# A change to a kernel

A Trainium2 kernel in raw Bass. Each change is traced through the code before it is run; then its result is given, and at the end why.

## The inputs

From the reference program:

~~~python
kernel_name = 'mk_lm_tower_d1_tok_ids512_r4_c87c1f'
~~~

The reference program's inputs, by name, type and shape:

~~~text
x: int32 [2, 2048]
L0_tok_W: float32 [128, 50257]
L0_tok_b: float32 [128]
L0_attn_w_qkv: float32 [128, 384]
L0_attn_w_out: float32 [128, 128]
L0_attn_b_out: float32 [128]
L0_attn_norm_g: float32 [1, 8, 1, 1]
L0_attn_norm_b: float32 [1, 8, 1, 1]
L0_ffn_ln_g: float32 [128]
L0_ffn_ln_b: float32 [128]
L0_ffn_Wq: float32 [128, 128]
L0_ffn_Wk: float32 [128, 128]
L0_ffn_Wv: float32 [128, 128]
L0_ffn_Wo: float32 [128, 128]
L0_ffn_qn_g: float32 [64]
L0_ffn_kn_g: float32 [64]
L0_ffn_gate_W: float32 [128, 8]
L0_ffn_gate_b: float32 [8]
L0_ffn_W1: float32 [8, 128, 512]
L0_ffn_b1: float32 [8, 512]
L0_ffn_W2: float32 [8, 512, 128]
L0_ffn_b2: float32 [8, 128]
~~~

## The kernel

This version passes the check below. Parts that the changes do not touch are left out, as marked.

~~~python
from contextlib import ExitStack
import numpy as np
import concourse.bass as bass
from concourse import mybir
F32 = mybir.dt.float32
F16 = mybir.dt.float16
I32 = mybir.dt.int32
ALU = mybir.AluOpType
ACT = mybir.ActivationFunctionType
AX = mybir.AxisListType.X
P = 128
B, N, D = 2, 2048, 128
NT = N // P
T = B * NT
HA, DA = 8, 16
HS, DS = 2, 64
# ... lines 17 to 19 left out
CH = 512
# ... lines 21 to 25 left out
VW = 2 * DS + 1
# ... lines 27 to 33 left out
def tower(nc, ids, emb_rows, consts, consts16, rows, cols, w_qkv, w_out, w_sm, w_o, w_gate, w12_rows, b2, out):
    with ExitStack() as ctx:
# ... lines 36 to 60 left out
        v16 = sb("v16", [P, T, HS, VW], F16)
# ... lines 62 to 116 left out
        qk2 = sb("qk2", [P, B, 4 * DS])
        ss = sb("ss", [P, 2, 3, B * 4])
        qkn = sb("qkn", [P, B, 4 * DS])
        mx = sb("mx", [P, 2, 4, NQ, HS])
        mpad = sb("mpad", [P, 4, HS, DS], F16)
# ... lines 122 to 128 left out
        phi = late(PR * CH // 2, F16).rearrange("p (i t) -> p i t", t=CH)
        plo = late(PR * CH // 2, F16).rearrange("p (i t) -> p i t", t=CH)
        oT, y32 = late(CH), late(CH)
        qm = late(CH, F16).rearrange("p (i t) -> p i t", t=CH)
        rl = sb("rl", [P, HS, 4])
        och = sb("och", [P, 4, D])
        gt = sb("gt", [P, 2, 4, E])
        gl = sb("gl", [P, 3, 4])
        gT = sb("gT", [E, CH])
        sqf = sq[:].rearrange("p b h j -> p (b h j)")
        stage = [sqf[:, 0:512], sqf[:, 512:1024]]
        scaled = [x2_all[:].rearrange("p i b d -> p (i b d)"), hxT_all[:].rearrange("p i b t -> p (i b t)")]
        hid = cst[:, C_POS:C_POS + 4 * CH].rearrange("p (u t) -> p u t", u=4)
        hhi = sqf[:, 0:2 * CH].bitcast(F16).rearrange("p (u t) -> p u t", u=4)
        hlo = sqf[:, 2 * CH:4 * CH].bitcast(F16).rearrange("p (u t) -> p u t", u=4)
        gs = sb("gs", [P, B * NQ, 4, E])
        ps = ctx.enter_context(nc.psum_tensor("ps", [P, 8, 512], F32))
        names = """load_c load_a load_w load_s load_stage load_stage1 whigh_ready wlow_ready setup stats veps
            rstd hb_ready xn_ready xnT_ps xn0_sb xsT_sb x0_link qkT_ps qkT_sb qkv_ps qkv_sb dt_ps
            dt_sb sq_act sq_dve state_ps sgc_ready sg_ready x_ps var_ready r_ready gr_ready grmu_ready coef ao_ready aoT_ps
            aoT_sb pr_ps h1_ready attn0 attnT0_ps attnT0_sb front_link core_link direct_link pos_ready stats2
            st2_link agg2 rr_ready x2_ready x2T_ps hxT_sb qkv2_ps sqqk ss_ready rn_ready qkn_ready
            vhi_ready vlo_ready qkd_ps hi_ready lo_ready sm_ps sm_used max_link mneg mrow_ps mrow_sb s_ps
            p_ready plo_pool plo_dve pv_done o_link o_used oT_ps oT_sb y_ps yhi_ready ylo_ready
            lg_ps lg_link lg_ready eg_ready gate_ready gT_ps gT_sb b2_ps h2_ready hid_ps hid_ready hhi_ready
            hlo_even hlo_odd l2_link x_sb v_link ao_link w2_done eo_used stored"""
# ... lines 155 to 160 stand in the diff
        QB = [1, 6]
        RING = 4
        HBANK = [0, 1, 2, 3]
        EBANK = [4, 6]
# ... lines 165 to 171 stand in the diff
            sp.dma_start(idx[:], ids).then_inc(S["load_c"], 16)
            sp.dma_start(row[:], rows).then_inc(S["load_a"], 16)
            sp.dma_start(cst[:, 0:C_POS + 2 * D], consts[:, 0:C_POS + 2 * D]).then_inc(S["load_a"], 16)
            sp.dma_start(wqkv[:].rearrange("p a d -> p (a d)"), w_qkv).then_inc(S["load_w"], 16)
            sp.dma_start(cst[:, C_POS + 2 * D:], consts[:, C_POS + 2 * D:]).then_inc(S["load_w"], 16)
            sp.dma_start(col[:], cols).then_inc(S["load_w"], 16)
            sp.dma_start(wout[:], w_out).then_inc(S["load_w"], 16)
            sp.dma_start(wsm[:], w_sm).then_inc(S["load_s"], 16)
            sp.dma_start(c16[:], consts16).then_inc(S["load_s"], 16)
            sp.dma_start(wo[:], w_o).then_inc(S["load_s"], 16)
            sp.dma_start(wgate[:], w_gate).then_inc(S["load_s"], 16)
            sp.dma_start(b2s[:], b2).then_inc(S["load_s"], 16)
            sp.wait_ge(S["var_ready"], 1)
            for n in range(2):
                sp.dma_start(stage[n], w12_rows[:, n * 512:(n + 1) * 512]).then_inc(S[STAGED[n]], 16)
            for n in range(2, NPIECE):
                sp.wait_ge(S["wlow_ready"], n - 1)
                sp.dma_start(stage[n % 2], w12_rows[:, n * 512:(n + 1) * 512]).then_inc(S[STAGED[n % 2]], 16)
            for m in range(B * NQ):
                c, b = m // B, m % B
                sp.wait_ge(S["eo_used"], (m + 1) * E * 4 + 8)
# ... lines 193 to 197 left out
        def _(pool):
# ... lines 199 to 237 left out
            def weights_low(n):
                piece = w12[:, 4 * n:4 * n + 4]
                pool.wait_ge(S["whigh_ready"], n + 1)
                g.tensor_tensor(piece[:, :, 1, :], scaled[n % 2].rearrange("p (w d) -> p w d", d=D),
                                piece[:, :, 0, :], ALU.subtract).then_inc(S["wlow_ready"], 1)
            front(0, 0)
            gather(4, 6)
            for i in range(2):
                g.memset(kv[i][:, :, :, 2 * DA:2 * DA + 1], 1.0).then_inc(S["setup"], 1)
                g.memset(kv[i][:, :, :, 2 * DA + 1:], 0.0).then_inc(S["setup"], 1)
            g.memset(sg[:], 0.0).then_inc(S["setup"], 1)
            front(1, 1)
            g.memset(v16[:, :, :, DS:DS + 1], 1.0).then_inc(S["setup"], 1)
            g.memset(mpad[:], 0.0).then_inc(S["setup"], 1)
            pool.wait_ge(S["setup"], 10)
            pool.wait_ge(S["load_a"], 32)
            out_bias(0)
            out_bias(1)
            gather(6, 16)
            coefs(0)
            state_add(0)
            front(2, 0)
            def step_a(c, nxt, more=2, tail=True):
                if tail:
                    coefs(c - 1)
                state_add(c)
                if more >= 2:
# ... lines 265 to 274 stand in the diff
                    step_a(c + u, 1 - u)
            def both_norms(c):
                par = c % 2
                pool.wait_ge(S["stats2"], c + 1)
                g.tensor_tensor(rr[par][:, 1], rr[par][:, 0], mhalf[:, 0:B], ALU.pow).then_inc(S["rr_ready"], 1)
            def l2_factors(c):
                par = c % 2
                pool.wait_ge(S["ss_ready"], c + 1)
                g.tensor_tensor(ss[:, par, 1], ss[:, par, 0], l2_eps, ALU.add).then_inc(S["l2_link"], 1)
                pool.wait_ge(S["l2_link"], c + 1)
# ... lines 285 to 290 stand in the diff
            coefs(NT - 2)
            both_norms(2)
            l2_factors(0)
            for c in range(NT):
                if c + 1 < NT:
                    l2_factors(c + 1)
                if c + 3 < NT:
                    both_norms(c + 3)
                if c == 0:
                    coefs(NT - 1)
            def low_y(m):
                pool.wait_ge(S["yhi_ready"], m + 1)
                g.tensor_tensor(ylo[:, m * CH:(m + 1) * CH], y32, yhi[:, m * CH:(m + 1) * CH],
                                ALU.subtract).then_inc(S["ylo_ready"], 1)
            for s in range(NSTEP + LAG):
                for i in (2 * s, 2 * s + 1):
                    if s < NSTEP and on_pool(i):
                        lo = STEPS[s][2] * P
                        pool.wait_ge(S["p_ready"], i + 1)
                        if i >= PR:
# ... lines 311 to 316 stand in the diff
            low_y(LAST)
        @block.scalar
        def _(act):
            a = nc.scalar
            def shifted(c, par, first=False):
                act.wait_ge(S["xnT_ps"], c + 1)
                a.copy(xnT[par].rearrange("p b t -> p (b t)"), ps[:, 0, 0:B * P]).then_inc(S["xn0_sb"], 1)
                if first:
                    act.wait_ge(S["x0_link"], 2)
                for b in range(B):
                    last = a.activation(xsT[par][:, b], ps[:, 0, b * P:(b + 1) * P], ACT.Identity, bias=x0[:, b:b + 1])
                last.then_inc(S["xsT_sb"], 1)
            def queries_keys(c, par, first=False):
                act.wait_ge(S["qkT_ps"], c + 1)
                if not first:
                    a.copy(kT[par].rearrange("p b t -> p (b t)"), ps[:, 1, B * P:])
                spread = ps[:, 1, B * P:] if first else ps[:, 1, 0:B * P]
                for z in range(4):
                    a.activation(qv[par][:, z].rearrange("p b t -> p (b t)"), spread,
                                 ACT.Copy, scale=cst[:, C_ROW + z:C_ROW + z + 1])
# ... lines 337 to 358 left out
            def weights_high(n):
                act.wait_ge(S[STAGED[n % 2]], 16 * (n // 2 + 1))
                a.activation(w12[:, 4 * n:4 * n + 4, 0, :], stage[n % 2].rearrange("p (w d) -> p w d", d=D),
                             ACT.Copy, scale=WS)
                a.activation(scaled[n % 2], stage[n % 2], ACT.Copy, scale=WS).then_inc(S["whigh_ready"], 1)
# ... lines 364 to 383 left out
            for b in range(B):
                sums_out(0, 0, b, first=True)
            def step_a(c, nxt, more=True, read=True):
                cur = 1 - nxt
                if more:
                    shifted(c + 1, nxt)
                    queries_keys(c + 1, nxt)
                    rows_out(c + 1, nxt, 0)
                sums_out(c, cur, 0, read=read)
                ao_out(c - 1)
                if more:
                    rows_out(c + 1, nxt, 1)
                sums_out(c, cur, 1, read=read)
                for n in WAT[c]:
                    weights_high(n)
            step_a(1, 0, read=False)
            for c in range(2, NT - 2, 2):
                for u in range(2):
                    step_a(c + u, 1 - u)
            step_a(NT - 2, 1)
# ... lines 404 to 410 stand in the diff
            def squares(c):
                q = QB[c % 2]
                act.wait_ge(S["qkv2_ps"], c + 1)
                if c:
                    act.wait_ge(S["ss_ready"], c)
                a.activation(qk2[:], ps[:, q:q + B, 0:2 * D], ACT.Square).then_inc(S["sqqk"], 1)
                a.copy(v16[:, 2 * c:2 * c + B, :, 0:DS],
                       ps[:, q:q + B, 2 * D:3 * D].rearrange("p b (h d) -> p b h d", h=HS)).then_inc(S["vhi_ready"], 1)
            def high_qk(c):
                act.wait_ge(S["qkd_ps"], c + 1)
                bank = t_bank(c)
                a.activation(chunk(qh, c), ps[:, bank, 0:2 * P].rearrange("p (b t) -> p b t", b=B),
                             ACT.Copy, scale=qkg8[:])
                a.activation(chunk(kh, c), ps[:, bank, 2 * P:].rearrange("p (b t) -> p b t", b=B),
                             ACT.Copy, scale=col[:, K_KG:K_KG + 1]).then_inc(S["hi_ready"], 1)
            normed_T(0)
            squares(0)
            for b in range(B):
# ... lines 429 to 442 stand in the diff
                act.wait_ge(S["mrow_ps"], it + 1)
                a.copy(qm[:, it % 2], ps[:, row_bank(it), :]).then_inc(S["mrow_sb"], 1)
            def out_part(m, j):
                if j == 1:
                    act.wait_ge(S["oT_ps"], m + 1)
                    a.copy(oT, ps[:, 5, :]).then_inc(S["oT_sb"], 1)
                if j == 2:
                    act.wait_ge(S["y_ps"], m + 1)
                    if m:
                        act.wait_ge(S["ylo_ready"], m)
                    a.copy(y32, ps[:, 5, :])
                    a.copy(yhi[:, m * CH:(m + 1) * CH], ps[:, 5, :]).then_inc(S["yhi_ready"], 1)
                if j == 3:
                    act.wait_ge(S["lg_ready"], m + 1)
                    a.activation(gt[:, 1], gt[:, 0], ACT.Exp).then_inc(S["eg_ready"], 1)
# ... lines 458 to 464 stand in the diff
                    lo = STEPS[s][2] * P
                    for i in (2 * s, 2 * s + 1):
                        act.wait_ge(S["s_ps"], s + 1)
                        if i >= QR:
                            act.wait_ge(S[low_sem(i - QR)], low_count(i - QR))
                        if i >= PR:
                            act.wait_ge(S["pv_done"], i - PR + 1)
                        a.activation(p32[:, i % QR, lo:], ps[:, i % 3, lo:], ACT.Exp)
                        a.activation(phi[:, i % PR, lo:], ps[:, i % 3, lo:], ACT.Exp).then_inc(S["p_ready"], 1)
                        if s in RAT and i == 2 * s:
# ... lines 475 to 480 stand in the diff
            a.preload_act_table(ACT.Gelu_apprx_tanh)
            for n in range(NEXP):
                for f in range(FT):
                    k = n % E * FT + f
                    act.wait_ge(S["hid_ps"], n * FT + f + 1)
                    act.wait_ge(S["hlo_even" if f % 2 == 0 else "hlo_odd"], 2 * n + f // 2 + 1)
                    a.activation(hid[:, f], ps[:, HBANK[f], :], ACT.Gelu_apprx_tanh,
                                 bias=col[:, K_B1 + k:K_B1 + k + 1], scale=1.0 / WS).then_inc(S["hid_ready"], 1)
                    if n * FT + f in ACT_AT:
                        out_part(LAST, ACT_AT.index(n * FT + f) + 1)
        @block.vector
        def _(dve):
            v = nc.vector
            for i, (name, size) in enumerate([("hid_ready", RING), ("w2_done", RING), ("hlo_even", 2), ("hlo_odd", 2),
                                              ("eo_used", 8)]):
                v.memset(credit[:, i:i + 1], 0.0).then_inc(S[name], size)
            def token_bias(c0, c1):
                v.tensor_tensor(pos[:, c0:c1], pos[:, c0:c1], row[:, R_TB:R_TB + D].unsqueeze(1).to_broadcast([P, c1 - c0, D]),
                                ALU.add).then_inc(S["pos_ready"], 1)
            dve.wait_ge(S["load_a"], 32)
# ... lines 501 to 547 left out
            v.tensor_scalar(qkg8[:], col[:, K_QG:K_QG + 1], float(DS) ** 0.5, None, ALU.mult).then_inc(S["pos_ready"], 1)
# ... lines 549 to 657 left out
            def sum_squares(c):
                dve.wait_ge(S["sqqk"], c + 1)
                v.tensor_reduce(ss[:, c % 2, 0], qk2[:].rearrange("p b (g e) -> p (b g) e", e=DS), AX, ALU.add
                                ).then_inc(S["ss_ready"], 1)
            def low_v(c):
                q = QB[c % 2]
                dve.wait_ge(S["vhi_ready"], c + 1)
                v.tensor_tensor(v16[:, 2 * c:2 * c + B, :, DS + 1:],
                                ps[:, q:q + B, 2 * D:3 * D].rearrange("p b (h e) -> p b h e", h=HS),
                                v16[:, 2 * c:2 * c + B, :, 0:DS], ALU.subtract).then_inc(S["vlo_ready"], 1)
            def unit_qk(c):
                q = QB[c % 2]
                dve.wait_ge(S["rn_ready"], c + 1)
                if c:
                    dve.wait_ge(S["qkd_ps"], c)
                v.tensor_tensor(qkn[:].rearrange("p b (g e) -> p b g e", e=DS),
                                ps[:, q:q + B, 0:4 * DS].rearrange("p b (g e) -> p b g e", e=DS),
                                ss[:, c % 2, 2].rearrange("p (b g) -> p b g", b=B).unsqueeze(3)
                                .to_broadcast([P, B, 4, DS]), ALU.mult).then_inc(S["qkn_ready"], 1)
            def low_qk(c):
                bank = t_bank(c)
                dve.wait_ge(S["hi_ready"], c + 1)
                v.scalar_tensor_tensor(chunk(ql, c), ps[:, bank, 0:2 * P].rearrange("p (b t) -> p b t", b=B),
                                       qkg8[:], chunk(qh, c), ALU.mult, ALU.subtract)
                v.scalar_tensor_tensor(chunk(kl, c), ps[:, bank, 2 * P:].rearrange("p (b t) -> p b t", b=B),
                                       col[:, K_KG:K_KG + 1], chunk(kh, c), ALU.mult, ALU.subtract
                                       ).then_inc(S["lo_ready"], 1)
            masked(NT - 2, 0)
            variances(NT - 3, 1)
            state_out(NT - 2, 0)
            dve.wait_ge(S["h1_ready"], NT - 3)
            stats2(0)
            two_norms(0)
            masked(NT - 2, 1)
            state_out(NT - 2, 1)
            outputs(NT - 3, 1)
            stats2(1)
            two_norms(1)
# ... lines 696 to 702 stand in the diff
            normed2(1)
            stats2(2)
            two_norms(2)
            h1_out(NT - 2)
            sum_squares(0)
            low_v(0)
            def row_max(it, r, kb, w, k, heads):
                dve.wait_ge(S["sm_ps"], k + 1)
                if it >= 2 and (r, kb) == (0, 0):
                    dve.wait_ge(S["mneg"], it - 1)
                if len(heads) == 1:
                    v.tensor_reduce(mx[:, it % 2, r, kb, heads[0]:heads[0] + 1], ps[:, 5, 0:w], AX, ALU.max).then_inc(S["sm_used"], 1)
                else:
                    v.tensor_reduce(mx[:, it % 2, r, kb], ps[:, 3:5, 0:w], AX, ALU.max).then_inc(S["sm_used"], 1)
                c = ITEMS[it][0]
                if (r, kb, heads[-1]) == (3, c, HS - 1):
                    dve.wait_ge(S["sm_used"], k + 1)
                    if it:
                        dve.wait_ge(S["mrow_ps"], it)
                    v.tensor_reduce(mpad[:, :, :, 0], mx[:, it % 2, :, 0:c + 1].rearrange("p r k h -> p r h k"), AX, ALU.max
                                    ).then_inc(S["mneg"], 1)
            def single_max(i):
# ... lines 725 to 735 stand in the diff
                    low_qk(c - 1)
                if c == 3:
                    h1_out(NT - 1)
                if c + 3 < NT:
                    if c + 3 >= NT - 2:
                        dve.wait_ge(S["h1_ready"], c + 4)
                    stats2(c + 3)
                    two_norms(c + 3)
                if c + 1 < NT:
                    low_v(c + 1)
                if c == 0:
                    variances(NT - 1, 1)
                if c == 1:
# ... lines 749 to 756 stand in the diff
                if j == 3:
                    lg = ps[:, 5, 0:4 * E].rearrange("p (r e) -> p r e", e=E)
                    dve.wait_ge(S["lg_ps"], m + 1)
                    v.tensor_reduce(gl[:, 0], lg, AX, ALU.max).then_inc(S["lg_link"], 1)
                    dve.wait_ge(S["lg_link"], 3 * m + 1)
                    v.tensor_tensor(gt[:, 0], lg, gl[:, 0].unsqueeze(2).to_broadcast([P, 4, E]), ALU.subtract
                                    ).then_inc(S["lg_ready"], 1)
                if j == 4:
                    dve.wait_ge(S["eg_ready"], m + 1)
                    v.tensor_reduce(gl[:, 1], gt[:, 1], AX, ALU.add).then_inc(S["lg_link"], 1)
                    dve.wait_ge(S["lg_link"], 3 * m + 2)
                    v.reciprocal(gl[:, 2], gl[:, 1]).then_inc(S["lg_link"], 1)
                    dve.wait_ge(S["lg_link"], 3 * m + 3)
                    v.scalar_tensor_tensor(gs[:, m], gt[:, 1], 1.0 / WS, gl[:, 2].unsqueeze(2).to_broadcast([P, 4, E]),
                                           ALU.mult, ALU.mult).then_inc(S["gate_ready"], 1)
                if j == 5:
                    dve.wait_ge(S["b2_ps"], m + 1)
                    hc = h_all[:, ds(8 * (m // 2) + m % 2, 4, step=2), :]
                    v.tensor_tensor(hc, ps[:, 5, :].rearrange("p (r d) -> p r d", r=4), hc, ALU.add
                                    ).then_inc(S["h2_ready"], 1)
            def head_out(it):
                dve.wait_ge(S["pv_done"], 2 * (FIRST + [NSTEP])[it + 1])
                if it:
                    dve.wait_ge(S["oT_ps"], it)
                o = ps[:, 6:8, 0:4 * (DS + 1)].rearrange("p h (r e) -> p h r e", r=4)
                v.reciprocal(rl[:], o[:, :, :, DS]).then_inc(S["o_link"], 1)
                dve.wait_ge(S["o_link"], it + 1)
                v.tensor_tensor(och[:].rearrange("p r (h d) -> p h r d", h=HS), o[:, :, :, 0:DS],
                                rl[:].unsqueeze(3).to_broadcast([P, HS, 4, DS]), ALU.mult).then_inc(S["o_used"], 1)
            for s in range(NSTEP + LAG + 8):
                if s == 0:
                    unit_qk(NT - 1)
                    low_qk(NT - 2)
                for part in MSLOT.get(s, ())[:1]:
                    row_max(*part, (0, 1))
# ... lines 792 to 796 left out
                for i in (2 * s, 2 * s + 1):
                    if s < NSTEP and not on_pool(i):
                        lo = STEPS[s][2] * P
                        dve.wait_ge(S["p_ready"], i + 1)
                        if i >= PR:
                            dve.wait_ge(S["pv_done"], i - PR + 1)
                        v.tensor_tensor(plo[:, i % PR, lo:], p32[:, i % QR, lo:], phi[:, i % PR, lo:], ALU.subtract
                                        ).then_inc(S["plo_dve"], 1)
                for part in MSLOT.get(s, ())[1:]:
                    row_max(*part, (0, 1))
                for m in range(LAST):
                    if s - YAT[m] in DVE_Y:
                        out_part(m, DVE_Y.index(s - YAT[m]) + 3)
            dve.wait_ge(S["wlow_ready"], NPIECE)
# ... lines 811 to 832 left out
            for n in range(NEXP):
                for f in range(FT):
                    halves(n, f)
                    if n * FT + f in DVE_AT:
                        out_part(LAST, DVE_AT.index(n * FT + f) + 3)
# ... lines 838 to 840 left out
        def _(pe):
            t_ = nc.tensor
            def mm(o, l, r, start=True, stop=True):
                return t_.matmul(o, l, r, start=start, stop=stop, skip_group_check=True)
# ... lines 845 to 852 left out
            def project(c, par, first=False):
# ... lines 854 to 856 left out
                mm(ps[:, 1, 0:B * P], wqkv[:, 0], xnT[par].rearrange("p b t -> p (b t)"))
                mm(ps[:, 1, B * P:], wqkv[:, 1], xsT[par].rearrange("p b t -> p (b t)")).then_inc(S["qkT_ps"], 1)
            def project_rows(c, par, b, first=False):
                if not (first and b == 0):
                    pe.wait_ge(S["qkv_sb"], 2 * c + b)
                mm(ps[:, 2, 0:D], xnT[par][:, b], wqkv[:, 0])
                mm(ps[:, 2, 2 * D:3 * D], xnT[par][:, b], wqkv[:, 2])
                mm(ps[:, 2, D:2 * D], xsT[par][:, b], wqkv[:, 1]).then_inc(S["qkv_ps"], 1)
# ... lines 865 to 869 left out
            def out_project(c):
                pe.wait_ge(S["aoT_sb"], c + 1)
                for b in range(B):
                    last = mm(ps[:, 0, (B + b) * P:(B + b + 1) * P], aoT[:, b], wout[:])
                last.then_inc(S["pr_ps"], 1)
            def dots(par, b, still, moving, bank=3):
                for z in range(2):
                    half = slice(z * 64, (z + 1) * 64)
                    last = mm(ps[:, bank + z, :].rearrange("p (v t) -> p v t", v=4), still[par][half, b], moving[par][half, :, b])
                last.then_inc(S["dt_ps"], 1)
            def sums(c, par, b, first=False, state=True):
# ... lines 881 to 883 left out
                mm(ps[:, 5 + b, 0:D].rearrange("p (h e) -> p h e", e=DA), upper, kv[par][:, b, :, DA:2 * DA], stop=first)
                if not first:
                    mm(ps[:, 5 + b, 0:D], last_row, V1[1 - par][:, b], start=False)
                    pe.wait_ge(S["sg_ready"], 2 * c + b - 1)
                    mm(ps[:, 5 + b, D:D + HA * XW], qT[par][:, b], sg[:, b], start=False)
# ... lines 889 to 892 left out
                mm(ps[:, 7, 0:HA * XW], qk[par][:, b, D:], kv[par][:, b].rearrange("p h w -> p (h w)")
# ... lines 894 to 910 left out
            for b in range(B):
# ... lines 912 to 920 left out
                for h in range(HA):
                    at = D + h * XW + DA
                    last = mm(ps[:, 5 + b, at:at + DA], dtm[:, b, h], kv[0][:, b, h, DA:2 * DA], start=False)
                last.then_inc(S["x_ps"], 1)
            xn_T(2, 0, first=True)
            def step_a(c, nxt, more=True, first=False):
# ... lines 927 to 936 left out
                for b in range(B):
                    pe.wait_ge(S["dt_sb"], 2 * c + b + 1)
                    for h in range(HA):
                        at = D + h * XW
                        last = mm(ps[:, 5 + b, at:at + XW], dtm[:, b, h], kv[cur][:, b, h], start=False)
# ... lines 942 to 955 left out
            def normed_T(c):
                pe.wait_ge(S["x2_ready"], c + 1)
                if c == 2:
                    pe.wait_ge(S["h1_ready"], NT - 1)
                if c > 2:
                    pe.wait_ge(S["hxT_sb"], c)
                if c == 4:
                    pe.wait_ge(S["aoT_sb"], NT)
                if c == 5:
                    pe.wait_ge(S["h1_ready"], NT)
                for b in range(B):
                    last = t_.transpose(ps[:, x2_bank(c), b * P:(b + 1) * P], x2[c % 2][:, b], ident)
                last.then_inc(S["x2T_ps"], 1)
            def project2(c):
# ... lines 970 to 975 left out
                for b in range(B):
                    last = mm(ps[:, QB[c % 2] + b, 0:3 * D], hxT[c % 2][:, b], wsm[:])
                last.then_inc(S["qkv2_ps"], 1)
            def unit_T(c):
                pe.wait_ge(S["qkn_ready"], c + 1)
                if c >= 2:
                    pe.wait_ge(S["lo_ready"], c - 1)
                else:
                    pe.wait_ge(S["hxT_sb"], 2)
                if c == NT - 1:
                    pe.wait_ge(S["mrow_sb"], 1)
                for i in range(4):
                    b = i % 2
                    last = t_.transpose(ps[:, t_bank(c), i * P:(i + 1) * P],
                                        qkn[:, b, i // 2 * P:(i // 2 + 1) * P], ident)
                last.then_inc(S["qkd_ps"], 1)
            c, cur = NT - 1, 1
            for b in range(B):
                pe.wait_ge(S["qkT_sb"], c + 1)
                pe.wait_ge(S["dt_sb"], 2 * c + b)
                dots(cur, b, kT, qv)
                sums(c, cur, b, state=False)
                if b == 0:
                    normed_T(0)
            project2(0)
            for b in range(B):
                pe.wait_ge(S["dt_sb"], 2 * c + b + 1)
                for h in range(HA):
                    at = D + h * XW
                    last = mm(ps[:, 5 + b, at:at + XW], dtm[:, b, h], kv[cur][:, b, h], start=False)
                last.then_inc(S["x_ps"], 1)
            normed_T(1)
            out_T(NT - 2)
# ... lines 1009 to 1019 stand in the diff
                if c == 2:
                    pe.wait_ge(S["hxT_sb"], 5)
                    out_project(NT - 1)
                if 0 <= c - 5 < 8:
                    row_scores((c - 5) // HS, (c - 5) % HS)
            def mask(o, z, h, negative):
                half = slice(h * DS, (h + 1) * DS)
                return mm(o, spread16[z][half], negative[z][half], start=False)
            def row_scores(r, h):
                if (r, h) == (0, 0):
                    pe.wait_ge(S["hi_ready"], 4)
                else:
                    pe.wait_ge(S["sm_used"], 2 * r + h)
                half, w = slice(h * DS, (h + 1) * DS), (r + 1) * P
                mm(ps[:, 5, 0:w], qh[half, r * P:w], kh[half, 0:w], stop=False)
                for z in range(2):
                    last = mask(ps[:, 5, w - P:w], z, h, neg_qk)
                last.then_inc(S["sm_ps"], 1)
            guard = None
            def pair_scores(it, r, kb, w, k):
                nonlocal guard
                c, b = ITEMS[it]
                q, at = b * N + c * CH + r * P, b * N + kb * CH
                if it == 1 and k == 8:
                    pe.wait_ge(S["lo_ready"], NT - 1)
                if it == 2 and (r, kb) == (0, 0):
                    pe.wait_ge(S["hi_ready"], NT)
                if guard:
                    pe.wait_ge(*guard)
                for h in range(HS):
                    half = slice(h * DS, (h + 1) * DS)
                    last = mm(ps[:, 3 + h, 0:w], qh[half, q:q + P], kh[half, at:at + w], stop=kb < c)
                if kb == c:
                    for z in range(2):
                        for h in range(HS):
                            last = mask(ps[:, 3 + h, w - P:w], z, h, neg_qk)
                last.then_inc(S["sm_ps"], 1)
                guard = S["sm_used"], k + 1
# ... lines 1058 to 1060 left out
            def max_row(it):
# ... lines 1062 to 1065 left out
                for r in range(4):
                    last = mm(ps[:, row_bank(it), r * P:(r + 1) * P], mpad[:, r].rearrange("p h e -> p (h e)"), minus16)
# ... lines 1068 to 1070 left out
            def scores(s):
                it, kt, r0, diag = STEPS[s]
# ... lines 1073 to 1083 left out
                lo, at = r0 * P, b * N + kt * P
                q0 = b * N + c * CH
                for still, moving in ((kh, qh), (kl, qh), (kh, ql)):
                    for h in range(HS):
                        half = slice(h * DS, (h + 1) * DS)
                        mm(ps[:, (2 * s + h) % 3, lo:], still[half, at:at + P], moving[half, q0 + lo:q0 + CH],
                           start=still is kh and moving is qh, stop=False)
                if diag:
                    for z in range(2):
                        for h in range(HS):
# ... lines 1094 to 1096 left out
                for h in range(HS):
                    half = slice(h * DS, (h + 1) * DS)
                    last = mm(ps[:, (2 * s + h) % 3, lo:], onehot[half], qm[half, it % 2, lo:], start=False)
                last.then_inc(S["s_ps"], 1)
            def out_part(m, j):
# ... lines 1102 to 1109 left out
                if j == 2:
                    pe.wait_ge(*bank5)
                    pe.wait_ge(S["oT_sb"], m + 1)
                    mm(ps[:, 5, :], wo[:], oT).then_inc(S["y_ps"], 1)
                    bank5 = S["yhi_ready"], m + 1
                if j == 3:
                    pe.wait_ge(*bank5)
                    pe.wait_ge(S["yhi_ready"], m + 1)
                    mm(ps[:, 5, 0:4 * E].rearrange("p (r e) -> p r e", e=E), upper[0:1, :],
                       row[0:1, R_GB:R_GB + E].unsqueeze(1).to_broadcast([1, 4, E]), stop=False)
                    for r in range(4):
                        last = mm(ps[:, 5, r * E:(r + 1) * E], y32[:, r * P:(r + 1) * P], wgate[:], start=False)
                    last.then_inc(S["lg_ps"], 1)
                    bank5 = S["lg_ready"], m + 1
                if j == 4:
                    pe.wait_ge(*bank5)
                    pe.wait_ge(S["gate_ready"], m + 1)
                    for r in range(4):
                        last = t_.transpose(ps[0:E, 5, r * P:(r + 1) * P], gs[:, m, r], ident)
                    last.then_inc(S["gT_ps"], 1)
                    bank5 = S["gT_sb"], m + 1
                if j == 5:
                    pe.wait_ge(*bank5)
                    pe.wait_ge(S["gT_sb"], m + 1)
                    for r in range(4):
# ... lines 1135 to 1176 stand in the diff
            pe.wait_ge(S["o_used"], len(ITEMS))
            def up(n, f):
                pe.wait_ge(S["hid_ready"], n * FT + f + 1)
                if n % E == 0 and f == 0:
                    pe.wait_ge(S["ylo_ready"], n // E + 1)
                w = n % E * FT + f
                y = slice(n // E * CH, (n // E + 1) * CH)
                o = ps[:, HBANK[f], :]
                mm(o, w12[:, w, 0, :], yhi[:, y], stop=False)
                mm(o, w12[:, w, 0, :], ylo[:, y], start=False, stop=False)
                mm(o, w12[:, w, 1, :], yhi[:, y], start=False).then_inc(S["hid_ps"], 1)
            def down(n, f):
                pe.wait_ge(S["hlo_even" if f % 2 == 0 else "hlo_odd"], 2 * n + f // 2 + 1 + 2)
                if f == 0:
                    pe.wait_ge(S["eo_used"], 4 * n + 4)
                w = E * FT + n % E * FT + f
                for r in range(4):
                    o = ps[:, EBANK[n % 2], r * D:(r + 1) * D]
                    hi, lo = hhi[:, f, r * P:(r + 1) * P], hlo[:, f, r * P:(r + 1) * P]
                    mm(o, hi, w12[:, w, 0, :], start=(f == 0 and r == 0), stop=False)
                    mm(o, hi, w12[:, w, 1, :], start=False, stop=False)
                    last = mm(o, lo, w12[:, w, 0, :], start=False, stop=f == FT - 1)
# ... lines 1199 to 1201 left out
            for n in range(NEXP):
                for f in range(FT):
# ... lines 1204 to 1208 left out
                    if n * FT + f in PE_AT:
                        out_part(LAST, PE_AT.index(n * FT + f) + 1)
def plan():
    items = [(c, b) for c in range(NQ) for b in range(B)]
    steps, first, parts = [], [], []
    k = 8
    for it, (c, b) in enumerate(items):
        first.append(len(steps))
        steps += [(it, 4 * c + d, d, True) for d in range(4)] + [(it, kt, 0, False) for kt in range(4 * c)]
        if it:
            for kb in range(c + 1):
                for r in range(4):
                    parts.append((it, r, kb, CH if kb < c else (r + 1) * P, k))
                    k += 1
    due = [None, 2, 6] + [f - 3 for f in first[3:]]
    mslot, done, credit = {}, 0, 0.0
    for s in range(1, len(steps)):
        left = [(sum(p[0] <= it for p in parts) - done, due[it] - s) for it in range(1, len(items)) if due[it] >= s]
        credit += max((n / (d + 1) for n, d in left), default=0)
        count = max([int(credit + 1e-6)] + [n - 2 * d for n, d in left])
        for part in parts[done:done + count]:
            mslot.setdefault(s, []).append(part)
        done, credit = done + count, max(credit - count, 0)
    assert done == len(parts)
    for it in range(1, len(items)):
        assert max(s for s, ps in mslot.items() for p in ps if p[0] == it) <= due[it]
    rat = {first[it] - 1: it for it in range(1, len(items))}
    o_at = [e - 1 + LAG for e in first[1:] + [len(steps)]]
    y_at = []
    for m in range(len(items)):
        y_at.append(max(o_at[m], y_at[-1] + 8) if m else o_at[0])
# ... lines 1240 to 1245 stand in the diff
ITEMS, STEPS, FIRST, MSLOT, RAT, OAT, YAT = plan()
NSTEP = len(STEPS)
NMAX = 8 + sum(len(p) for p in MSLOT.values())
PE_AT, ACT_AT, DVE_AT = [1, 6, 11, 18, 23], [5, 10, 16, 22], [12, 16, 24]
def chunk(x, c):
    return x[:].rearrange("p (b t) -> p b t", b=B)[:, :, c * P:(c + 1) * P]
def t_bank(c):
    return 5 if c == NT - 1 else 3 + c % 2
def row_bank(it):
    return 3 if it else 5
# ... lines 1256 to 1262 stand in the diff
    return sum(on_pool(j) == on_pool(i) for j in range(i + 1))
def constants():
    c = np.zeros((P, C_END), np.float32)
    i = np.arange(P)
    c[:, C_ID:C_ID + P] = np.eye(P)
    c[:, C_U:C_U + P] = i[:, None] <= i[None, :]
    c[:, C_L:C_L + P] = i[:, None] >= i[None, :]
    c[P - 1, C_LAST:C_LAST + P] = 1.0
    c[:, C_ROW:C_ROW + 4] = i[:, None] // DA % 4 == np.arange(4)[None, :]
    c[:, C_HEAD:C_HEAD + HA] = i[:, None] // DA == np.arange(HA)[None, :]
    where = np.arange(NT)[None, :] * P + i[:, None] + 1
    c[:, C_INV:C_INV + NT] = 1.0 / where
    place = np.arange(1, N + 1, dtype=np.float32)[:, None]
    k = np.arange(D)
    exponent = (np.where(k % 2 == 0, k, k + 1).astype(np.float32) / np.float32(D)).astype(np.float32)
    angle = (place / np.power(np.float32(10000.0), exponent)).astype(np.float32)
    pe = np.where(k % 2 == 0, np.cos(angle), np.sin(angle)).astype(np.float32)
    c[:, C_POS:C_END] = pe.reshape(NT, P, D).transpose(1, 0, 2).reshape(P, NT * D)
    c16 = np.zeros((P, K16, P), np.float16)
    c16[:, 0] = -np.eye(P)
    c16[[0, DS], 1] = 1.0
    for z in range(2):
        src = z * DS + i % DS
# ... lines 1286 to 1323 left out
~~~

## The check

Each version is built for the chip and then run in the instruction-level simulator with its race detector on. The run must end, and the outputs must be finite and agree with the reference within bounds. A version can fail by a data race, a semaphore race, a deadlock, NaN or inf, wrong values, a read of memory that it has not written, or a refusal by the build. The simulator fills memory that was never written with NaN and refuses most reads of bytes that still belong to an earlier tile.

## Change 1, to the kernel above

~~~diff
--- before.py
+++ after.py
@@ -155,6 +155,7 @@
         S = {name: sem(name) for name in names.split()}
         GATHERED = [sem(f"gathered{c}") for c in range(NT)]
         NPIECE = 2 * E * FF // 512
+        NEARLY = 13
         SUMS = [xall[i][:, :, D:].rearrange("p b (h w) -> p b h w", w=XW) for i in range(2)]
         V1 = [xall[i][:, :, 0:D] for i in range(2)]
         STAGED = ["load_stage", "load_stage1"]
@@ -165,7 +166,7 @@
         LAST = B * NQ - 1
         NEXP = B * NQ * E
         ds = bass.ds
-        WAT = {c: [n for n in range(NPIECE) if n * 10 // NPIECE + 4 == c] for c in range(NT)}
+        WAT = {c: [n for n in range(NEARLY) if n + 1 == c] for c in range(NT)}
         block = ctx.enter_context(nc.Block())
         @block.sync
         def _(sp):
@@ -265,10 +266,10 @@
                     front(c + 2, 1 - nxt)
                 if more:
                     out_bias(c + 1)
+                for n in WAT[c - 1]:
+                    weights_low(n)
                 if 16 + 2 * c <= T:
                     gather(14 + 2 * c, 16 + 2 * c)
-                for n in WAT[c]:
-                    weights_low(n)
             step_a(1, 0, tail=False)
             for c in range(2, NT - 2, 2):
                 for u in range(2):
@@ -285,6 +286,8 @@
                 g.tensor_tensor(ss[:, par, 2], ss[:, par, 1], mhalf[:, 0:8], ALU.pow).then_inc(S["rn_ready"], 1)
             coefs(NT - 3)
             state_add(NT - 2)
+            for n in WAT[NT - 3]:
+                weights_low(n)
             both_norms(0)
             out_bias(NT - 1)
             both_norms(1)
@@ -311,6 +314,8 @@
                             pool.wait_ge(S["pv_done"], i - PR + 1)
                         g.tensor_tensor(plo[:, i % PR, lo:], p32[:, i % QR, lo:], phi[:, i % PR, lo:], ALU.subtract
                                         ).then_inc(S["plo_pool"], 1)
+                if s in WLATE:
+                    weights_low(NEARLY + WLATE.index(s))
                 for m in range(LAST):
                     if s == YAT[m] + 3:
                         low_y(m)
@@ -404,7 +409,7 @@
             def normed_T(c):
                 act.wait_ge(S["x2T_ps"], c + 1)
                 if c == 0:
-                    act.wait_ge(S["wlow_ready"], NPIECE)
+                    act.wait_ge(S["wlow_ready"], NEARLY)
                 a.activation(hxT[c % 2].rearrange("p b t -> p (b t)"), ps[:, x2_bank(c), 0:B * P],
                              ACT.Identity, bias=col[:, K_LB:K_LB + 1], scale=col[:, K_LG:K_LG + 1]
                              ).then_inc(S["hxT_sb"], 1)
@@ -429,14 +434,14 @@
                 sums_out(NT - 1, 1, b)
             normed_T(1)
             ao_out(NT - 2)
+            squares(1)
             def step_b(c):
-                if c + 1 < NT:
-                    squares(c + 1)
+                high_qk(c)
                 if c == 2:
                     ao_out(NT - 1)
                 if c + 2 < NT:
                     normed_T(c + 2)
-                high_qk(c)
+                    squares(c + 2)
             for c in range(BTAIL):
                 step_b(c)
             def max_row(it):
@@ -458,7 +463,6 @@
                 if j == 4:
                     act.wait_ge(S["gT_ps"], m + 1)
                     a.activation(gT[:], ps[0:E, 5, :], ACT.Copy, scale=WS).then_inc(S["gT_sb"], 1)
-            squares(NT - 1)
             max_row(0)
             for s in range(NSTEP + LAG + 6):
                 if s < NSTEP:
@@ -475,6 +479,8 @@
                             max_row(RAT[s])
                     if s < 2:
                         high_qk(NT - 2 + s)
+                    if s in WLATE:
+                        weights_high(NEARLY + WLATE.index(s))
                 for m in range(LAST):
                     if s - YAT[m] in ACT_Y:
                         out_part(m, ACT_Y.index(s - YAT[m]) + 1)
@@ -696,7 +702,7 @@
             h1_out(NT - 3)
             masked(NT - 1, 0)
             variances(NT - 2, 0)
-            dve.wait_ge(S["wlow_ready"], NPIECE)
+            dve.wait_ge(S["wlow_ready"], NEARLY)
             normed2(0)
             masked(NT - 1, 1)
             outputs(NT - 2, 0)
@@ -725,11 +731,11 @@
                 r, h = i // HS, i % HS
                 row_max(0, r, 0, (r + 1) * P, i, (h,))
             def step_b(c):
+                unit_qk(c)
                 if c + 2 < NT:
                     normed2(c + 2)
                 if c + 1 < NT:
                     sum_squares(c + 1)
-                unit_qk(c)
                 if 0 <= c - 6 < 8:
                     single_max(c - 6)
                 if c:
@@ -749,8 +755,8 @@
                     outputs(NT - 1, 1)
             for c in range(BTAIL):
                 step_b(c)
+            unit_qk(NT - 2)
             sum_squares(NT - 1)
-            unit_qk(NT - 2)
             low_qk(NT - 3)
             low_v(NT - 1)
             def out_part(m, j):
@@ -1009,11 +1015,10 @@
             out_project(NT - 2)
             project2(1)
             def step_b(c):
+                unit_T(c)
                 if c + 2 < NT:
                     normed_T(c + 2)
-                if c + 2 < NT:
                     project2(c + 2)
-                unit_T(c)
                 if c == 1:
                     pe.wait_ge(S["hxT_sb"], 4)
                     out_T(NT - 1)
@@ -1135,42 +1140,43 @@
                         last = mm(ps[:, 5, r * D:(r + 1) * D], gT[:, r * P:(r + 1) * P], b2s[:])
                     last.then_inc(S["b2_ps"], 1)
                     bank5 = S["h2_ready"], m + 1
-            def values(s):
+            def values(s, h):
                 it, kt, r0, diag = STEPS[s]
                 b = ITEMS[it][1]
                 first = s in FIRST
-                if s == 0:
+                if s == 0 and h == 0:
                     pe.wait_ge(S["qkn_ready"], NT)
                     pe.wait_ge(S["vlo_ready"], NT)
-                if first and it:
+                if first and it and h == 0:
                     pe.wait_ge(S["o_used"], it)
-                for h in range(HS):
-                    i = 2 * s + h
-                    pe.wait_ge(S[low_sem(i)], low_count(i))
-                    vt = v16[:, 2 * kt + b, h, :]
-                    for r in range(r0, 4):
-                        o = ps[:, 6 + h, r * (DS + 1):(r + 1) * (DS + 1)]
-                        mm(o, phi[:, i % PR, r * P:(r + 1) * P], vt[:, 0:DS + 1], start=first and r == 0)
-                        mm(o[:, 0:DS], phi[:, i % PR, r * P:(r + 1) * P], vt[:, DS + 1:], start=False)
-                        last = mm(o, plo[:, i % PR, r * P:(r + 1) * P], vt[:, 0:DS + 1], start=False)
-                    last.then_inc(S["pv_done"], 1)
+                i = 2 * s + h
+                pe.wait_ge(S[low_sem(i)], low_count(i))
+                vt = v16[:, 2 * kt + b, h, :]
+                for r in range(r0, 4):
+                    o = ps[:, 6 + h, r * (DS + 1):(r + 1) * (DS + 1)]
+                    mm(o, phi[:, i % PR, r * P:(r + 1) * P], vt[:, 0:DS + 1], start=first and r == 0)
+                    mm(o[:, 0:DS], phi[:, i % PR, r * P:(r + 1) * P], vt[:, DS + 1:], start=False)
+                    last = mm(o, plo[:, i % PR, r * P:(r + 1) * P], vt[:, 0:DS + 1], start=False)
+                last.then_inc(S["pv_done"], 1)
             max_row(0)
             for s in range(NSTEP + LAG + 6):
                 if s < NSTEP:
                     scores(s)
                 if s < 2:
                     unit_T(NT - 2 + s)
-                for part in MSLOT.get(s, ())[:1]:
-                    pair_scores(*part)
                 if s in RAT:
                     max_row(RAT[s])
                 if LAG <= s < NSTEP + LAG:
-                    values(s - LAG)
-                for part in MSLOT.get(s, ())[1:]:
+                    values(s - LAG, 0)
+                for part in MSLOT.get(s, ())[:1]:
                     pair_scores(*part)
+                if LAG <= s < NSTEP + LAG:
+                    values(s - LAG, 1)
                 for m in range(LAST):
                     if s - YAT[m] in PE_Y:
                         out_part(m, PE_Y.index(s - YAT[m]) + 1)
+                for part in MSLOT.get(s, ())[1:]:
+                    pair_scores(*part)
             pe.wait_ge(S["wlow_ready"], NPIECE)
             pe.wait_ge(S["p_ready"], 2 * NSTEP)
             pe.wait_ge(S["sm_used"], NMAX)
@@ -1240,6 +1246,7 @@
     return items, steps, first, mslot, rat, o_at, y_at
 BTAIL = NT - 2
 PR, QR = 6, 6
+WLATE = [52, 60, 66]
 LAG = 2
 K16 = 8
 PE_Y, ACT_Y, DVE_Y = [1, 2, 3, 6, 7], [1, 2, 4, 6], [3, 5, 8]
@@ -1256,7 +1263,7 @@
 def x2_bank(c):
     return 1 if c == 0 else 3 if c == 1 else 0
 def on_pool(i):
-    return i % 4 != 3 if i < 2 * (NSTEP - 18) else i % 2 == 0
+    return i < 2 * 16 or (i % 4 != 3 if i < 2 * (NSTEP - 18) else i % 2 == 0)
 def low_sem(i):
     return "plo_pool" if on_pool(i) else "plo_dve"
 def low_count(i):
~~~

### Trace

Step 1. The hunks in order.
- `NEARLY = 13` and the new `WAT`: piece n goes to step n+1, for 13 pieces only. Touches stage, scaled, w12.
- Pool `step_a`: `weights_low` for `WAT[c - 1]`, now before the gather.
- Pool: `WAT[NT - 3]` after `state_add(NT - 2)`.
- Pool attention loop: `weights_low(NEARLY + WLATE.index(s))`.
- ACT `normed_T(0)` and the DVE wait before `normed2(0)`: `wlow_ready` 16 becomes 13.
- ACT `step_b`: order becomes `high_qk(c)`, `normed_T(c+2)`, `squares(c+2)`, with `squares(1)` ahead of the loop.
- ACT attention loop: late `weights_high`; the trailing `squares(NT - 1)` is removed.
- DVE `step_b`: `unit_qk(c)` comes first, and `unit_qk(NT - 2)` precedes `sum_squares(NT - 1)`.
- PE `step_b`: `unit_T(c)` comes first.
- PE `values` is split by h; `max_row`, `pair_scores` and `out_part` are reordered.
- `WLATE = [52, 60, 66]`; `on_pool` is true for i < 32.

Step 2. Counts. N/CH = 4, so NSTEP = 2*(4+8+12+16) = 80. FIRST is 0, 4, 8, 16, 24, 36, 48, 64. WLATE covers three pieces, which fits NPIECE = 16 (E = 8, FF = 512). E and FF themselves are in left-out lines. All WLATE values lie below 80, inside ACT's `if s < NSTEP`.
ACT `step_a` runs c = 1..14, so `WAT[1]`..`WAT[13]` give n = 0..12. Pool `step_a` runs c = 1..13 and uses `WAT[0]`..`WAT[12]`, n = 0..11; the added loop takes `WAT[13]`, n = 12. The late loop takes 13, 14, 15 on both sides. Each piece is done once, in order.

Step 3. Can the staging ring deadlock or be overwritten? SP loads piece n after `sp.wait_ge(S["wlow_ready"], n - 1)`, which means `weights_low(n-2)` is complete. ACT at the end of step c runs `weights_high(c-1)`, whose load needs `weights_low(c-3)`; Pool does that in its step c-1, needing `weights_high(c-3)` from ACT's step c-2. Middle trip c = 7: ACT piece 6, load after `wlow_ready` 5, Pool's step 6 makes piece 4. No cycle. `scaled[n % 2]` and `stage[n % 2]` are rewritten only after that same load, hence after their last reader.
First trip: `weights_high(0)` at the end of ACT step 1 needs the load behind `var_ready` 1. ACT's `ao_out(0)` stands before it, and chunk 0's output depends on the variance, so this is met.
Whether `x2_all`, `hxT_all` or w12 have another user during c = 1..3 stands in left-out lines.

Step 4. Late pieces. `scaled[1]` is `hxT_all`, `scaled[0]` is `x2_all`. At s = 52 ACT writes `hxT_all`: is PE's last read over? ACT ran `squares(15)` in `step_b(13)`, waiting for `qkv2_ps` 16, incremented by `project2(15)`. Yes. At s = 60 it writes `x2_all`: ACT waited `x2T_ps` 16 in `normed_T(15)`. At s = 66 piece 15's load waits for `wlow_ready` 14, Pool's work at s = 52, so `scaled[1]` has been read.
Pool at s = 52 waits for `whigh_ready` 14 from ACT at s = 52. ACT there needs the low parts for i-6 = 98, 99 and `pv_done` 99, 100, all of step 49, which Pool has passed. No cycle.
PE and DVE still wait for `wlow_ready` NPIECE before reading w12 or writing `hhi` over the stage. Whether `late(...)` overlays x2_all or hxT_all is in lines left out.

Step 5. The 13-piece gates. `normed_T(0)` writes hxT and `normed2(0)` writes x2; pieces 11 and 12 are the last early readers, and `wlow_ready` 13 covers both. Pool makes it before `both_norms(0)`, which `normed2(0)` needs anyway.

Step 6. Reordered `step_b`, cross-engine. Step c: DVE `unit_qk(c)` needs `rn_ready` c+1 (Pool after `sum_squares(c)`, DVE step c-1) and `qkd_ps` c (PE step c-1). PE `unit_T(c)` needs `qkn_ready` c+1 and `lo_ready` c-1 (`low_qk(c-2)`, DVE step c-1). ACT `high_qk(c)` needs `unit_T(c)`. PE `normed_T(c+2)` needs `normed2(c+2)`, then ACT, `project2(c+2)`, `squares(c+2)`; the last waits `ss_ready` c+2, DVE's `sum_squares(c+1)` in step c, which needs ACT's step c-1. All edges point backward or along one step.
Special trips: c = 1, PE's `out_T(NT - 1)` needs DVE `outputs(NT-1, 1)` in step 1, fed by Pool's `coefs(NT-1)` after `l2_factors(1)` and `both_norms(3)`, both from DVE step 0. c = 2, `normed_T(4)` needs `aoT_sb` 16 from ACT's `ao_out(15)`, placed after `high_qk(2)`, whose `unit_T(2)` now comes first on PE. c = 3, `normed_T(5)` needs `h1_ready` 16, DVE step 3 after `sum_squares(4)` and `low_qk(2)`, both fed by step 2. Last, c = 13: chunk 15 is loaded and squared, replacing the removed call.

Step 7. Bank conflicts. The Trainium skill's PSUM page has any two engines on one bank and quadrant collide, reads included. `unit_qk(c)` reads QB banks while ACT's v copy might read them: `low_v(c)` in DVE step c-1 waited for `vhi_ready` c+1, so ACT is done. `project2(c+2)` rewrites chunk c's banks: its own waits are left out, yet `unit_T(c)` before it on PE waits for `qkn_ready` c+1, which follows squares, `low_v(c)` and `unit_qk(c)`. `unit_T(0)` in bank 3 waits `hxT_sb` 2, ACT's read of bank 3. x2 reuse: `normed2(2)` follows `unit_qk(0)`, which rests on `project2(0)`, hence on `normed_T(0)`. `scores(0)` on banks 0 and 1 against `unit_qk(14)`: its waits are left out, and `unit_qk(14)` only moved earlier.

Step 8. The `values` split. `pv_done` still rises in order of i. `o_used` is waited at h = 0 and covers banks 6 and 7. `pair_scores` between halves waits `guard`. At s in RAT, `max_row` in bank 3 now precedes part 0. Parts of that item are due by first-3 and RAT is first-1, so `mneg` is met. The guard handling inside `max_row` is left out, but the old order already had later parts following it. ACT's copy at step s needs `pv_done` 2s-5 (values of s-3), so part 0 waiting before `values(s-2, 1)` closes no loop.
DVE takes `row_max` part 0, then `head_out` with both halves' `pv_done`; PE issues both before anything DVE must answer. `out_part` before the remaining parts: PE offsets 1, 2, 3, 6, 7 need DVE offsets 3, 5, 8 of earlier trips only (`gate_ready` offset 5 before 6; `h2_ready` 8 before 9).

Step 9. `on_pool`: `low_sem` and `low_count` derive from it, and both engine loops use it. Slot reuse is held by `pv_done` and by ACT's wait on i-QR. The first DVE part is i = 35, count 1. Consistent.

Step 10. No fault found. The riskiest new access is ACT's write of `hxT_all` at s = 52, closed by `act.wait_ge(S["qkv2_ps"], c + 1)` in `squares(15)`. The remaining doubt is early aliasing of x2_all, hxT_all and w12 in unprinted lines. The forecast is a pass.

Verdict before the run: it passes the check (chance of passing: 80 in 100).

### Result

The version passed the check. It also gave the right result on a Trainium2 chip.

## Why change 1 passed

A near version deadlocked:

~~~text
DeadlockException: Deadlock detected!
simulate(): machine quiescent with 21 timeline(s) still parked — deadlock:
  core 0 I-1472: parked on SemWait { wait: SyncWait { sync_type: semaphore, id: 152, ant_name: Some("x2T_ps"), wait_mode: sem_ge_imm, wait_value: Some(1), wait_reg: None }, receive_overhead_ns: 4 }
  core 0 I-4048: parked on SemWait { wait: SyncWait { sync_type: semaphore, id: 107, ant_name: Some("wlow_ready"), wait_mode: sem_ge_imm, wait_value: Some(13), wait_reg: None }, receive_overhead_ns: 11 }
[cut]
~~~

From that version to this one:

~~~diff
--- before.py
+++ after.py
@@ -287,4 +287,6 @@
             coefs(NT - 3)
             state_add(NT - 2)
+            for n in WAT[NT - 3]:
+                weights_low(n)
             both_norms(0)
             out_bias(NT - 1)
@@ -436,9 +438,8 @@
             def step_b(c):
                 high_qk(c)
-                if c + 2 < NT:
-                    normed_T(c + 2)
                 if c == 2:
                     ao_out(NT - 1)
                 if c + 2 < NT:
+                    normed_T(c + 2)
                     squares(c + 2)
             for c in range(BTAIL):
~~~

The change lowers the gate in `normed_T(0)` and before `normed2(0)` from `NPIECE` to `NEARLY`, which is 13. So at least thirteen early `weights_low` calls must be issued on Pool ahead of anything that depends on those gates.

`WAT` puts piece n at step n+1. ACT's `step_a` runs c = 1..14 and makes pieces 0..12. Pool's `step_a` runs c = 1..13 over `WAT[c - 1]`, so it makes only 0..11. The thirteenth increment comes from the loop `for n in WAT[NT - 3]: weights_low(n)`, which stands before `both_norms(0)`.

The near version lacks that loop, so `wlow_ready` stops at 12. Pool's next call is piece 13, in the attention loop, which cannot be reached. The message fits: I-4048 is parked on `wlow_ready` at 13, likely the DVE wait before `normed2(0)`. Without `normed2(0)`, PE has no `x2_ready` and does not issue the transposes of its `normed_T(0)`, so I-1472 is parked on `x2T_ps` at 1, likely ACT in `normed_T(0)`.

The second hunk removes another cycle, which the near run did not reach. In the near version ACT's `step_b(2)` calls `normed_T(4)`, which waits for `x2T_ps` at 5, before `ao_out(NT - 1)`. PE's `normed_T(4)` first waits for `aoT_sb` at `NT`, which `ao_out(NT - 1)` supplies by the trace's reading; its body is left out. This version calls `ao_out(NT - 1)` first, as the kernel before the change did.

The deciding rule comes from the code: where each increment is 1, a wait for k needs k increments issued before the waiter's dependents. The kernel before the change waited for `NPIECE` and ran Pool's `weights_low` over `WAT[c]`, c = 4..13, all inside `step_a`.

The trace in hindsight. The forecast was right. Step 2 decided it by counting pieces 0..11 in Pool's `step_a` and giving piece 12 to the added loop; step 5 placed that loop before `both_norms(0)`. Step 10 named the late write to `hxT_all` as riskiest, whereas the near run shows the count of 13. Step 6 covered the second hunk when it traced `aoT_sb` 16 to `ao_out(15)` after `high_qk(2)`.

Step 8 is false in "due by first-3": `due = [None, 2, 6]` with first 4 and 8 gives first-2 for items 1 and 2. Its conclusion stands, since RAT is first-1.

Steps 3, 4, 7 and 8 rested partly on left-out lines: early use of `x2_all`, `hxT_all` and w12, the overlay of `late(...)`, the waits in `project2` and `scores`, the guard in `max_row`, and the place where DVE calls `head_out`. The pass settles these for the simulator; the chip gave the right result too.

To carry over. When a semaphore gate is lowered to a part count and the work is shifted between loops, count the producer's increments over its own trip range, which may be one shorter than its feeder's, and check that the last one is issued before the waiter's dependents.
